# A change to a kernel

A Trainium2 kernel in raw Bass. Each change is traced through the code before it is run; then its result is given, and at the end why.

## The inputs

From the reference program:

~~~python
kernel_name = 'mk_flamingo_gated_d2_seqx_r8_2a051a'
~~~

The reference program's inputs, by name, type and shape:

~~~text
x: float32 [64, 128, 128]
ctx_1024: float32 [64, 77, 128]
mask_BxS2_bf1: bool [64, 77]
g_xattn: float32 [2]
g_ffn: float32 [2]
L0_xattn_Wq: float32 [128, 1024]
L0_xattn_Wk: float32 [128, 1024]
L0_xattn_Wv: float32 [128, 1024]
L0_xattn_Wo: float32 [1024, 128]
L0_xattn_bo: float32 [128]
L0_ffn_W_in: float32 [128, 512]
L0_ffn_b_in: float32 [512]
L0_ffn_W_out: float32 [512, 128]
L0_ffn_b_out: float32 [128]
L1_xattn_Wq: float32 [1024, 128]
L1_xattn_Wkv: float32 [2048, 128]
L1_xattn_Wout: float32 [128, 1024]
L1_xattn_b_out: float32 [128]
L1_ffn_W_fc: float32 [512, 128]
L1_ffn_W_proj: float32 [128, 512]
~~~

## The kernel

This version passes the check below. Parts that the changes do not touch are left out, as marked.

~~~python
from contextlib import ExitStack
import concourse.bass as bass
import concourse.mybir as mybir
F32 = mybir.dt.float32
F32R = mybir.dt.float32r
BF16 = mybir.dt.bfloat16
U8 = mybir.dt.uint8
ALU = mybir.AluOpType
ACT = mybir.ActivationFunctionType
X_AXIS = mybir.AxisListType.X
BATCH, QUERIES, KEYS, CH = 64, 128, 77, 128
HEADS, HEAD_DIM, FF = 16, 64, 512
INNER = HEADS * HEAD_DIM
GROUP = 4
GROUPS = BATCH // GROUP
PAIR = 2 * GROUP
HK = HEADS * KEYS
CHUNKS = -(-HK // 128)
# ... lines 19 to 25 stand in the diff
TAIL = KEYS - TILE_KEYS * (TILES - 1)
OCTET = PAIR * KEYS
QUARTERS = 4
BLOCKS = TILES * QUARTERS
PLAN = [3, 3, 3, 3, 3, 3, 2, 0]
RING = 6
VRING = 3
CTX = 4
# ... lines 34 to 37 left out
MASKED = 2.0 ** 100
STEPS, BETA, THRESHOLD = 5, 0.9, 1.0
def wait(engine, sem, value):
    if not isinstance(value, int) or value > 0:
        engine.wait_ge(sem, value)
# ... lines 43 to 56 left out
def context_buffers(nc, s, layer):
    c = {"C": s.enter_context(nc.sbuf_tensor(f"C_{layer}", [KEYPAD, CTX, GROUP, CH], F32)),
         "Chi": s.enter_context(nc.sbuf_tensor(f"Chi_{layer}", [128, CTX, KEYCOLS], F32R)),
         "Clo": s.enter_context(nc.sbuf_tensor(f"Clo_{layer}", [128, CTX, KEYCOLS], F32R)),
         "Vhi": s.enter_context(nc.sbuf_tensor(f"Vhi_{layer}", [128, 2, OCTET], F32R)),
         "Vlo": s.enter_context(nc.sbuf_tensor(f"Vlo_{layer}", [128, 2, OCTET], F32R))}
# ... lines 63 to 74 left out
def by_key(x, width):
    return x[:, 0:GROUP * width].rearrange("p (b k) -> p b k", k=width)[:, :, 0:KEYS]
def context_hi(nc, c, bank, g):
    nc.scalar.activation(by_key(c["Chi"][:, g % CTX, :], KEYS), by_key(bank, KEYPAD), ACT.Copy).then_inc(c["chi_out"], 1)
def context_lo(nc, c, bank, g):
    nc.vector.tensor_tensor(by_key(c["Clo"][:, g % CTX, :], KEYS), by_key(bank, KEYPAD),
                            by_key(c["Chi"][:, g % CTX, :], KEYS).bitcast(F32), ALU.subtract).then_inc(c["clo_out"], 1)
def tile_context(nc, pool, c, g):
# ... lines 83 to 85 left out
    for whole, tiled in ((c["Chi"], c["Vhi"]), (c["Clo"], c["Vlo"])):
        rows = by_key(whole[:, g % CTX, :], KEYS).bitcast(F32)
# ... lines 88 to 95 left out
def fold_weights(nc, p, layer, w, loaded, ctx, ctx_dram, ffn=None):
    names = ["q", "k", "v", "o"]
    turn = [n for n in names if n in w["turn"]]
    with ExitStack() as tmp:
# ... lines 100 to 102 left out
        gcol = tmp.enter_context(nc.sbuf_tensor(f"gcol{layer}", [128, 1], F32))
        borow = tmp.enter_context(nc.sbuf_tensor(f"borow{layer}", [128, CH], F32))
        banks = [tmp.enter_context(nc.psum_tensor(f"fold_bank{layer}_{i}", [128, 4, 128], F32)) for i in range(4)]
        ctx_banks = [tmp.enter_context(nc.psum_tensor(f"ctx_bank{layer}_{i}", [128, 512], F32)) for i in range(2)]
# ... lines 107 to 112 stand in the diff
        if layer == 0:
            wi = tmp.enter_context(nc.sbuf_tensor("wi", [128, FF], F32))
            wr = tmp.enter_context(nc.sbuf_tensor("wr", [128, FC, 128], F32))
            wq = tmp.enter_context(nc.sbuf_tensor("wq", [128, FC, 128], BF16))
# ... lines 117 to 122 left out
            p["spent"] += [n.num for n in (f_in, f_out, f_turned, f_back, f_step, padded, *sem.values())]
# ... lines 124 to 126 left out
        def _(sp):
            if layer == 0:
# ... lines 129 to 137 stand in the diff
                    sp.dma_start(p["X"][:, n * c:n * c + n, :],
                                 w["x"][n * c:n * c + n].rearrange("b q d -> q b d")).then_inc(p["x_in"][c], 16)
        @block.gpsimd
        def _(pool):
# ... lines 142 to 154 left out
        def _(pe):
# ... lines 156 to 196 left out
                    last.then_inc(sem["folded"], 1)
# ... lines 198 to 204 left out
            act.dma_start(gcol[:, :], w["gate"].partition_broadcast(128)).then_inc(sem["params_in"], 16)
            act.dma_start(borow[:, :], w["bias"].partition_broadcast(128)).then_inc(sem["params_in"], 16)
# ... lines 207 to 220 left out
                    act.wait_ge(sem["folded"], step + 1)
# ... lines 222 to 229 left out
            nc.scalar.activation(p["gate"][:, :], gcol[:, :], ACT.Tanh).then_inc(sem["gate_done"], 1)
        @block.vector
        def _(dve):
            for i in range(CTX):
                nc.vector.memset(ctx["C"][:, i, :, :], 0.0).then_inc(padded, 1)
            if layer == 0:
# ... lines 236 to 253 left out
                done(nc.vector.tensor_scalar(wq[:, :, :], wr[:, :, :], ROUND, None, ALU.subtract))
                for c in range(FC):
# ... lines 256 to 261 stand in the diff
                                        ALU.subtract).then_inc(centred, 1)
            for n, (hi, lo, scale) in enumerate(((p["Ahi"], p["Alo"], HEAD_DIM ** -0.5), (p["Bhi"], p["Blo"], 1.0))):
                if n == 1:
                    for g in range(2):
                        dve.wait_ge(ctx["chi_out"], g + 1)
# ... lines 267 to 276 left out
            for g in range(2, CTX):
                dve.wait_ge(ctx["chi_out"], g + 1)
# ... lines 279 to 281 left out
            nc.vector.tensor_scalar(p["gbias"][:, :], borow[:, :], p["gate"][:, 0:1], None, ALU.mult)
            if layer == 0:
                dve.wait_ge(f_back, 1)
# ... lines 285 to 291 stand in the diff
        def ps(name, shape):
            return s.enter_context(nc.psum_tensor(f"{name}_{layer}", shape, F32))
        def sem(name):
            handle = s.enter_context(nc.semaphore(f"{name}_{layer}"))
            if layer == 0:
# ... lines 297 to 311 stand in the diff
        VE = sb("VE", [128, GROUP])
        RS = sb("RS", [128, GROUP])
# ... lines 314 to 322 stand in the diff
        pO = ps("pO", [128, 512])
        first_banks = pP + pS[0:2]
# ... lines 325 to 364 stand in the diff
                sp.dma_start(p["values"][octet % 2, t, 2 * q:2 * q + 2, 0:rows, :].rearrange("h p c -> p h c"),
                             ST[0:rows, v % RING, :].rearrange("p (h c) -> p h c", c=2 * CH)).then_inc(sent[v % RING], 16)
            def fetch(t):
                octet, b = t // PAIR, t % PAIR
                if b == 0:
                    for i in range(RING):
                        sp.wait_ge(sent[i], 16 * sends((octet + 1) * BLOCKS, i))
                wait(sp, out_ready, t - VRING + 1)
                for n in range(TILES):
# ... lines 374 to 390 stand in the diff
            fetch(0)
            for t in range(BATCH):
                group, n = t // GROUP, MADE[t]
# ... lines 394 to 405 stand in the diff
                        sp.wait_ge(v_in[last % VRING], 16 * TILES * (last // VRING + 1))
                for kind, v in products(t):
                    n += 1
# ... lines 409 to 414 stand in the diff
        def _(pe):
            def turn_x(g):
                pe.wait_ge(xn_done, g + 1)
                if layer == 1:
                    pe.wait_ge(one_done, 1)
                for b in range(GROUP):
                    last = nc.tensor.transpose(pO[:, b * 128:b * 128 + 128], XN[:, b, :], p["ident"][:, :])
                last.then_inc(xt_turned, 1)
            def make_keys(bank, g, head):
                out, hi, lo = bank[:, 0:KEYCOLS], Chi[:, g % CTX, :], Clo[:, g % CTX, :]
                nc.tensor.matmul(out, p["Ahi"][:, head, :], hi, start=True, stop=False)
                nc.tensor.matmul(out, p["Alo"][:, head, :], hi, start=False, stop=False)
                return nc.tensor.matmul(out, p["Ahi"][:, head, :], lo, start=False, stop=True)
            def make_values(bank, v):
                octet, t, q = v // BLOCKS, v % BLOCKS // QUARTERS, v % QUARTERS
                rows = tile_rows(t)
                out = bank[0:rows, :]
                hi, lo = (c[:, octet % 2, 128 * t:128 * t + rows] for c in (Vhi, Vlo))
                bhi, blo = (p[n][:, 4 * q:4 * q + 4, :].rearrange("p h c -> p (h c)") for n in ("Bhi", "Blo"))
                nc.tensor.matmul(out, hi, bhi, start=True, stop=False)
                nc.tensor.matmul(out, hi, blo, start=False, stop=False)
                return nc.tensor.matmul(out, lo, bhi, start=False, stop=True)
# ... lines 437 to 452 stand in the diff
                nxt = cur and group + 1 < GROUPS
                todo = products(t) if cur else []
                def produce(j):
                    if j < len(todo):
# ... lines 457 to 462 stand in the diff
                                pe.wait_ge(clo_out, group + 2)
                            make_keys(pP[m % 2], group + 1, which).then_inc(made, 1)
                        else:
                            if t % PAIR == 0:
                                pe.wait_ge(tiled, 8 * (which // BLOCKS + 1))
                            make_values(pP[m % 2], which).then_inc(made, 1)
# ... lines 469 to 484 stand in the diff
                    return n, hh, 256 * n + rows * hh, rows
                def turn_probs(n):
# ... lines 487 to 494 left out
                    for c in range(c0, c1):
                        _, _, start, rows = chunk(c)
# ... lines 497 to 499 left out
                def weigh(n):
# ... lines 501 to 507 left out
                    for c in range(c0, c1):
                        tile, hh, _, rows = chunk(c)
                        last = nc.tensor.matmul(pO[:, 0:CH], PT[0:rows, c, :],
                                                V[(t - 1) % VRING][0:rows, tile, CH * hh:CH * hh + CH],
# ... lines 512 to 522 stand in the diff
                if b == 3 and cur and group + CTX < GROUPS:
# ... lines 524 to 569 stand in the diff
                nxt = cur and group + 1 < GROUPS
                todo = products(t) if cur else []
                def produced(j):
# ... lines 573 to 590 stand in the diff
                        c0, c1 = BANKS3[n]
                        rows = 128 if n < 2 else 8 * TAIL
                        act.wait_ge(p_turned, (t - 1) * 3 + n + 1)
                        if n == 0:
# ... lines 595 to 629 stand in the diff
                last.then_inc(bn_done, 1)
# ... lines 631 to 644 left out
            def statistics_after(g):
                rows = slice(g * GROUP, (g + 1) * GROUP)
# ... lines 647 to 658 left out
                if layer == 1:
                    nc.vector.tensor_scalar(p["rs"][:, rows], MV2[:, :, 1], EPS, None, ALU.add).then_inc(ve2_done, 1)
            if layer == 0:
# ... lines 662 to 721 stand in the diff
                    normalise(group + 1)
# ... lines 723 to 736 stand in the diff
            for t in range(BATCH + 1):
                if layer == 0 and t == PAIR - 1:
                    for c in range(1, 4):
                        dve.wait_ge(p["x_in"][c], 16)
# ... lines 741 to 748 stand in the diff
                nc.gpsimd.tensor_tensor(RS[:, :], VE[:, :], p["half"][:, 0:GROUP], ALU.pow).then_inc(rs_done, 1)
            def add_bias(g):
                pool.wait_ge(xn_done, g + 1)
# ... lines 752 to 757 stand in the diff
                out = PN[t % 2][:, HEADS * k0:HEADS * k1]
# ... lines 759 to 765 left out
                nc.gpsimd.tensor_tensor(out, e, scale, ALU.mult).then_inc(prob_ready, 1)
            def deviation_after(g):
                rows = slice(g * GROUP, (g + 1) * GROUP)
                pool.wait_ge(ve2_done, g + 1)
# ... lines 770 to 775 stand in the diff
                if b == 0 and nxt:
                    inverse_deviation(group + 1)
                if b == 2 and nxt:
                    add_bias(group + 1)
                if b == 3 and group + CTX < GROUPS:
# ... lines 781 to 788 stand in the diff
                    deviation_after(group - 1)
            if layer == 1:
                deviation_after(GROUPS - 1)
def quantised_ffn(nc, p, w, next_w, next_loaded, spiking):
    with ExitStack() as s:
        def sb(name, shape, dt=F32):
            return s.enter_context(nc.sbuf_tensor(name, shape, dt))
        def sem(name):
            return s.enter_context(nc.semaphore(name))
# ... lines 798 to 804 left out
        gate = sb("gate_f0", [128, 1])
# ... lines 806 to 818 left out
        with ExitStack() as q:
            gcol = q.enter_context(nc.sbuf_tensor("gcol_f0", [128, 1], F32))
# ... lines 821 to 828 left out
            pP = q.enter_context(nc.psum_tensor("pP", [128, 512], F32))
# ... lines 830 to 838 left out
            def _(sp):
# ... lines 840 to 847 left out
            def _(act):
                act.wait_ge(d["g"], 16)
                nc.scalar.activation(gate[:, :], gcol[:, :], ACT.Tanh).then_inc(tanh, 1)
# ... lines 851 to 853 left out
                nc.scalar.activation(spiking["Fhi"][:, :], pF[:, :], ACT.Copy).then_inc(s_hi, 1)
# ... lines 855 to 860 stand in the diff
            @block.tensor
            def _(pe):
# ... lines 863 to 876 left out
            def _(dve):
                count = [0]
# ... lines 879 to 983 left out
                def low(g, half):
                    dve.wait_ge(hi_out, g + 1)
                    if not isinstance(g, int) or g >= 2:
                        dve.wait_ge(up_ready, (g - 1) * FC)
                    nc.vector.tensor_tensor(LO[half][:, :], pX[half][:, :], HI[half][:, :],
                                            ALU.subtract).then_inc(lo_out, 1)
# ... lines 990 to 1108 left out
        def sb(name, shape, dt=F32):
            return s.enter_context(nc.sbuf_tensor("s_" + name, shape, dt))
        def ps(name, shape):
            return s.enter_context(nc.psum_tensor("s_" + name, shape, F32))
        def sem(name):
            return s.enter_context(nc.semaphore("s_" + name))
        Fhi, Flo, WP = w["Fhi"], w["Flo"], w["WP"]
        gcol, gate = sb("gcol", [128, 1]), sb("gate", [128, 1])
# ... lines 1117 to 1132 left out
        xc_done, xn_done, xt_turned, xhi_out, xlo_out = (sem(n) for n in (
            "xc_done", "xn_done", "xt_turned", "xhi_out", "xlo_out"))
# ... lines 1135 to 1194 left out
            def count(g, half, i):
                wait(pe, o_ready, g)
                pe.wait_ge(spiked[half], (i + 1) * STEPS)
                for k in range(STEPS):
                    last = nc.tensor.matmul(pC[:, :], p["identb"][:, :], SPK[:, half, k, :], start=k == 0,
                                            stop=k == LATER)
                last.then_inc(counted, 1)
# ... lines 1202 to 1219 left out
            def x_hi(g, half):
                act.wait_ge(xt_turned, g + 1)
                if has(g, -2):
                    act.wait_ge(up_ready, (g - 1) * FC)
                nc.scalar.activation(Xhi[half][:, :], pX[:, :], ACT.Copy).then_inc(xhi_out, 1)
# ... lines 1225 to 1257 left out
            def x_lo(g, half):
                dve.wait_ge(xhi_out, g + 1)
                if has(g, -2):
                    dve.wait_ge(up_ready, (g - 1) * FC)
                nc.vector.tensor_tensor(Xlo[half][:, :], pX[:, :], Xhi[half][:, :].bitcast(F32),
                                        ALU.subtract).then_inc(xlo_out, 1)
# ... lines 1264 to 1344 left out
def program(nc, a, out):
    with ExitStack() as s:
        def sb(name, shape, dt=F32):
            return s.enter_context(nc.sbuf_tensor(name, shape, dt))
        p = {
            "X": sb("X", [128, BATCH, CH]), "ident": sb("ident", [128, 128]), "identb": sb("identb", [128, 128], BF16),
            "ones": sb("ones", [1, 128]), "tick": sb("tick", [128, 1]), "rs": sb("rs_after", [128, BATCH]), "onesb": sb("onesb", [1, 128], BF16), "half": sb("half", [128, GROUP]),
            "gate": sb("gate", [128, 1]), "gbias": sb("gbias", [128, CH]), "mv": sb("mv", [128, BATCH, 2]),
            "rowmax": sb("rowmax", [128, BATCH]), "rowmin": sb("rowmin", [128, BATCH]),
            "x_in": [s.enter_context(nc.semaphore(f"x_in{c}")) for c in range(4)],
            "stored": [s.enter_context(nc.semaphore(f"stored{i}")) for i in range(2)],
            "const": s.enter_context(nc.semaphore("const")),
        }
        p["work"] = sb("work", [128, 4 * INNER])
# ... lines 1359 to 1375 stand in the diff
        with ExitStack() as f:
            ffn = {"W_in": a["L0_ffn_W_in"], "b_in": a["L0_ffn_b_in"], "W_out": a["L0_ffn_W_out"],
                   "b_out": a["L0_ffn_b_out"], "gate": a["g_ffn"][0:1],
# ... lines 1379 to 1387 stand in the diff
    import concourse.bacc as _bacc
# ... lines 1389 to 1392 left out
    for name, value in inputs.items():
# ... lines 1394 to 1402 left out
~~~

## The check

Each version is built for the chip and then run in the instruction-level simulator with its race detector on. The run must end, and the outputs must be finite and agree with the reference within bounds. A version can fail by a data race, a semaphore race, a deadlock, NaN or inf, wrong values, a read of memory that it has not written, or a refusal by the build. The simulator fills memory that was never written with NaN and refuses most reads of bytes that still belong to an earlier tile.

## Change 1, to the kernel above

~~~diff
--- before.py
+++ after.py
@@ -19,7 +19,9 @@
 LAST = HK - 128 * (CHUNKS - 1)
 KEYCOLS = GROUP * KEYS
 KEYPAD = KEYS + 1
-UNITS = [(0, 6), (6, 12), (12, 16)]
+UNITS = [(4 * u, 4 * u + 4) for u in range(4)]
+SCORES = len(UNITS)
+HALF = KEYPAD // 2
 BANKS3 = [(0, 4), (4, 8), (8, CHUNKS)]
 TILE_KEYS = 16
 TILES = -(-KEYS // TILE_KEYS)
@@ -107,6 +109,9 @@
         padded = tmp.enter_context(nc.semaphore(f"padded_{layer}"))
         if layer == 1:
             centred = tmp.enter_context(nc.semaphore("centred"))
+            m_in, bias_made = tmp.enter_context(nc.semaphore("m_in")), tmp.enter_context(nc.semaphore("bias_made"))
+            M8 = tmp.enter_context(nc.sbuf_tensor("M8", [BATCH, KEYS], U8))
+            MB = tmp.enter_context(nc.sbuf_tensor("MB", [BATCH, 4, KEYS], F32))
         sem = {n: tmp.enter_context(nc.semaphore(f"{n}_{layer}")) for n in
                ("params_in", "turned", "turned_out", "folded", "hi_done",
                 "lo_done", "gate_done")}
@@ -129,9 +134,15 @@
                 sp.dma_start(wi[:, :], ffn["W_in"]).then_inc(f_in, 16)
                 sp.dma_start(ffn["WOUT"][:, :, :], ffn["W_out"].rearrange("(c p) n -> p c n", p=128)).then_inc(f_out, 16)
                 load_weights(sp, p, w, loaded)
+            if layer == 1:
+                sp.dma_start(M8[:, :], w["mask"].rearrange("o (b k) -> (o b) k", k=KEYS)).then_inc(m_in, 16)
             sp.wait_ge(padded, CTX)
             for g in range(CTX):
                 load_context(sp, ctx, ctx_dram, g)
+            if layer == 1:
+                sp.wait_ge(bias_made, 1)
+                sp.dma_start(p["bias"], MB[:, :, :].rearrange("b h k -> b (h k)")).then_inc(p["bias_sent"], 16)
+                sp.wait_ge(p["bias_sent"], 16)
             if layer == 0:
                 for c in range(4):
                     n = BATCH // 4
@@ -256,6 +267,9 @@
                     nc.vector.tensor_scalar(WOUT[:, c, :], WOUT[:, c, :], ROUND, inv[:, 1, c:c + 1],
                                             ALU.subtract, ALU.mult)
             if layer == 1:
+                dve.wait_ge(m_in, 16)
+                nc.vector.tensor_scalar(MB[:, :, :], M8[:, :].unsqueeze(1).to_broadcast([BATCH, 4, KEYS]), MASKED, -MASKED,
+                                        ALU.mult, ALU.add).then_inc(bias_made, 1)
                 dve.wait_ge(loaded["q"], 16)
                 body = hd["q"][:, :, 0:CH - 1]
                 nc.vector.tensor_tensor(body, body, hd["q"][:, :, CH - 1:CH].to_broadcast([128, INNER_CHUNKS, CH - 1]),
@@ -285,7 +299,7 @@
                 nc.vector.tensor_copy(ffn["WIN"][:, :], pB[:, :])
 def tile_rows(t):
     return 128 if t < TILES - 1 else PAIR * TAIL
-def attention(nc, p, layer, ctx, ctx_dram, mask_dram):
+def attention(nc, p, layer, ctx, ctx_dram):
     with ExitStack() as s:
         def sb(name, shape, dt=F32):
             return s.enter_context(nc.sbuf_tensor(f"{name}_{layer}", shape, dt))
@@ -297,15 +311,17 @@
                 p["spent"].append(handle.num)
             return handle
         Chi, Clo, Vhi, Vlo = ctx["Chi"], ctx["Clo"], ctx["Vhi"], ctx["Vlo"]
-        G = sb("G", [128, 2, GROUP, HEADS, KEYS])
+        Ghi = sb("Ghi", [128, GROUP, 4, 4 * KEYS], F32R)
+        Glo = sb("Glo", [128, GROUP, 4, 4 * KEYS], F32R)
         ST = sb("ST", [128, RING, 512])
         V = [p["work"][:, TILES * 2 * CH * i:TILES * 2 * CH * (i + 1)].rearrange("p (t c) -> p t c", c=2 * CH)
              for i in range(VRING)]
         PT = sb("PT", [128, CHUNKS, QUERIES])
-        E = [sb(f"E{i}", [128, HEADS, KEYS]) for i in range(2)]
+        E = [sb(f"E{i}", [128, HEADS, KEYPAD]) for i in range(2)]
         PN = [sb(f"PN{i}", [128, HK]) for i in range(2)]
         XN = sb("XN", [128, GROUP, CH])
-        XT = sb("XT", [128, 2, GROUP, QUERIES])
+        XThi = sb("XThi", [128, 2, GROUP, QUERIES], F32R)
+        XTlo = sb("XTlo", [128, 2, GROUP, QUERIES], F32R)
         BN = sb("BN", [128, GROUP, 6])
         MV = sb("MV", [128, GROUP, 2])
         MV2 = sb("MV2", [128, GROUP, 2])
@@ -314,9 +330,6 @@
         MX = sb("MX", [128, HEADS])
         SM = sb("SM", [128, HEADS])
         RC = sb("RC", [128, 2, HEADS])
-        if layer == 1:
-            M8 = sb("M8", [1, 2, KEYCOLS], U8)
-            MB = sb("MB", [1, 2, KEYCOLS])
         pS = [ps(f"pS{u}", [128, 512]) for u in range(3)]
         pP = [ps(f"pP{i}", [128, 512]) for i in range(2)]
         pT = [ps(f"pT{i}", [128, 4, 128]) for i in range(2)]
@@ -325,40 +338,44 @@
         live = CH if layer == 0 else CH - 1
         c_in, ct_turned, chi_out, clo_out, tiled = (ctx[n] for n in ("c_in", "ct_turned", "chi_out", "clo_out", "tiled"))
         if layer == 1:
-            m_in, bias_ready = [sem("m_in0"), sem("m_in1")], sem("bias_ready")
-            bias_in, one_done = [sem("bias_in0"), sem("bias_in1")], sem("one_done")
+            bias_in, one_done, zero_done = [sem(f"bias_in{q}") for q in range(4)], sem("one_done"), sem("zero_done")
         score_ready, max_done, shifted, exp_done = sem("score_ready"), sem("max_done"), sem("shifted"), sem("exp_done")
-        sum_done, recip_done, prob_ready = sem("sum_done"), sem("recip_done"), sem("prob_ready")
-        made, made_out, first_made = sem("made"), sem("made_out"), sem("first_made")
+        half_done, sum_done, recip_done, prob_ready = sem("half_done"), sem("sum_done"), sem("recip_done"), sem("prob_ready")
+        made, made_out, lo_out = sem("made"), sem("made_out"), sem("lo_out")
+        first_made, first_hi, first_lo = sem("first_made"), sem("first_hi"), sem("first_lo")
         first_out = [sem("first_out0"), sem("first_out1")]
         sent = [sem(f"sent{i}") for i in range(RING)]
         v_in = [sem(f"v_in{i}") for i in range(VRING)]
         p_turned, p_out = sem("p_turned"), sem("p_out")
         out_ready, x_done, xb_done = sem("out_ready"), sem("x_done"), sem("xb_done")
         bn_done, mv_done, ve_done, rs_done, xn_done = sem("bn_done"), sem("mv_done"), sem("ve_done"), sem("rs_done"), sem("xn_done")
-        xt_turned, xt_out = sem("xt_turned"), sem("xt_out")
+        xt_turned, xhi_out, xlo_out = sem("xt_turned"), sem("xhi_out"), sem("xlo_out")
         bn2_done, mv2_done, ve2_done = sem("bn2_done"), sem("mv2_done"), sem("ve2_done")
         block = s.enter_context(nc.Block())
-        FIRST = BLOCKS + HEADS
         OCTETS = BATCH // PAIR
         def products(t):
             keys = [("key", (t % GROUP) * 4 + j) for j in range(4)] if t // GROUP + 1 < GROUPS else []
             octet, n = t // PAIR + 1, t % PAIR
             start = octet * BLOCKS + sum(PLAN[:n])
             values = [("value", start + j) for j in range(PLAN[n])] if octet < OCTETS else []
-            out = []
-            for j in range(4):
-                out += keys[j:j + 1] + values[j:j + 1]
-            return out
+            return values + keys
+        KINDS = [kind for t in range(BATCH) for kind, _ in products(t)]
         MADE = [0]
         for t in range(BATCH):
             MADE.append(MADE[-1] + len(products(t)))
+        def keys_to(m):
+            return KINDS[:m].count("key")
+        def step_cells(tile, g, quarter):
+            return tile[:, :, quarter, :] if g % 2 == 0 else tile[:, quarter, :, :]
+        def cell(tile, g, b, quarter):
+            return tile[:, b, quarter, :] if g % 2 == 0 else tile[:, quarter, b, :]
+        def head_rows(tile, g, head):
+            h = head % 4
+            return step_cells(tile, g, head // 4)[0:live, :, KEYS * h:KEYS * h + KEYS]
         def sends(n, i):
             return sum(1 for v in range(n) if v % RING == i)
         @block.sync
         def _(sp):
-            def load_mask(g):
-                sp.dma_start(M8[0:1, g % 2, :], mask_dram[0:1, g * KEYCOLS:(g + 1) * KEYCOLS]).then_inc(m_in[g % 2], 16)
             def send(v):
                 octet, t, q = v // BLOCKS, v % BLOCKS // QUARTERS, v % QUARTERS
                 rows = tile_rows(t)
@@ -374,17 +391,12 @@
                     keys = TILE_KEYS if n < TILES - 1 else TAIL
                     sp.dma_start(V[t % VRING][0:8 * keys, n, :], p["values"][octet % 2, n, :, b * keys:(b + 1) * keys, :]
                                  ).then_inc(v_in[t % VRING], 16)
-            def place_mask(g):
-                sp.wait_ge(bias_ready, g + 1)
-                for b in range(GROUP):
-                    sp.dma_start(G[CH - 1:CH, g % 2, b, :, :],
-                                 MB[0:1, g % 2, b * KEYS:(b + 1) * KEYS].unsqueeze(1).to_broadcast([1, HEADS, KEYS])
-                                 ).then_inc(bias_in[g % 2], 16)
+            def place_bias(g, quarter):
+                sp.dma_start(step_cells(Ghi, g, quarter)[CH - 1:CH, :, :].bitcast(F32),
+                             p["bias"][g * GROUP:(g + 1) * GROUP, :].unsqueeze(0)).then_inc(bias_in[quarter], 16)
             if layer == 1:
-                load_mask(0)
-                load_mask(1)
-                place_mask(0)
-                place_mask(1)
+                for quarter in range(4):
+                    place_bias(0, quarter)
             for v in range(BLOCKS):
                 sp.wait_ge(first_out[v % 2], v // 2 + 1)
                 send(v)
@@ -394,12 +406,6 @@
                 if t % GROUP == 0 and group + CTX < GROUPS:
                     sp.wait_ge(ct_turned, group + 1)
                     load_context(sp, ctx, ctx_dram, group + CTX)
-                if layer == 1 and t % GROUP == 0 and 1 <= group < GROUPS - 1:
-                    sp.wait_ge(bias_ready, group)
-                    load_mask(group + 1)
-                if layer == 1 and t % GROUP == 1 and 1 <= group < GROUPS - 1:
-                    sp.wait_ge(score_ready, group * 3 * GROUP)
-                    place_mask(group + 1)
                 if t % PAIR == 0 and t // PAIR >= 1:
                     for back in range(VRING):
                         last = t - 1 - back
@@ -409,6 +415,9 @@
                     if kind == "value":
                         sp.wait_ge(made_out, n)
                         send(v)
+                if layer == 1 and group + 1 < GROUPS:
+                    sp.wait_ge(score_ready, SCORES * (t + 1))
+                    place_bias(group + 1, t % GROUP)
                 if t + 1 < BATCH:
                     fetch(t + 1)
         @block.tensor
@@ -437,16 +446,17 @@
             pe.wait_ge(tiled, 4 * CTX)
             pe.wait_ge(chi_out, CTX)
             pe.wait_ge(clo_out, CTX)
-            for n in range(FIRST):
-                if n == BLOCKS:
-                    turn_x(0)
+            for n in range(BLOCKS):
                 wait(pe, first_out[n % 2], n // 2 - 1)
-                if n < BLOCKS:
-                    make_values(first_banks[n % 4], n).then_inc(first_made, 1)
+                make_values(first_banks[n % 4], n).then_inc(first_made, 1)
+            turn_x(0)
+            for h in range(HEADS):
+                if h < 4:
+                    pe.wait_ge(first_out[h % 2], (BLOCKS + h) // 2 - 1)
                 else:
-                    make_keys(first_banks[n % 4], 0, n - BLOCKS).then_inc(first_made, 1)
-            for i in range(2):
-                pe.wait_ge(first_out[i], FIRST // 2)
+                    pe.wait_ge(first_lo, h - 3)
+                make_keys(first_banks[h % 4], 0, h).then_inc(first_made, 1)
+            pe.wait_ge(first_lo, HEADS)
             def slot(t):
                 half, b, group = (t // GROUP) % 2, t % GROUP, t // GROUP
                 cur, prev = t < BATCH, t >= 1
@@ -457,6 +467,8 @@
                         kind, which = todo[j]
                         m = MADE[t] + j
                         wait(pe, made_out, m - 1)
+                        if m >= 2 and KINDS[m - 2] == "key":
+                            pe.wait_ge(lo_out, keys_to(m - 1))
                         if kind == "key":
                             if b == 0:
                                 pe.wait_ge(chi_out, group + 2)
@@ -469,16 +481,19 @@
                 def scores(u):
                     if not cur:
                         return
-                    if u == 0 and b == 0:
-                        pe.wait_ge(xt_out, group + 1)
-                        wait(pe, made_out, MADE[t])
-                    wait(pe, shifted, (t - 1) * 3 + u + 1)
-                    h0, h1 = UNITS[u]
-                    out = pS[u][:, 0:(h1 - h0) * KEYS]
-                    if layer == 1 and u == 0 and b == 0:
-                        pe.wait_ge(bias_in[half], 16 * GROUP * (group // 2 + 1))
-                    nc.tensor.matmul(out, XT[:, half, b, :], G[:, half, b, h0:h1, :].rearrange("p h k -> p (h k)"),
-                                     start=True, stop=True).then_inc(score_ready, 1)
+                    n = SCORES * t + u
+                    if b == 0:
+                        pe.wait_ge(xhi_out, group + 1)
+                        pe.wait_ge(xlo_out, group + 1)
+                        wait(pe, lo_out, HEADS * (group - 1) + 4 * (u + 1))
+                        if layer == 1:
+                            pe.wait_ge(bias_in[u], 16 * (group + 1))
+                    wait(pe, shifted, n - 2)
+                    out = pS[n % 3][:, 0:4 * KEYS]
+                    hi, lo = cell(Ghi, group, b, u), cell(Glo, group, b, u)
+                    nc.tensor.matmul(out, XThi[:, half, b, :], hi, start=True, stop=False)
+                    nc.tensor.matmul(out, XThi[:, half, b, :], lo, start=False, stop=False)
+                    nc.tensor.matmul(out, XTlo[:, half, b, :], hi, start=False, stop=True).then_inc(score_ready, 1)
                 def chunk(c):
                     n, hh = c // 2, c % 2
                     rows = 128 if n < TILES - 1 else 8 * TAIL
@@ -512,11 +527,13 @@
                                                 start=c == 0, stop=c == CHUNKS - 1)
                     if n == 2:
                         last.then_inc(out_ready, 1)
-                produce(0)
-                produce(1)
+                values = sum(1 for kind, _ in todo if kind == "value")
                 scores(0)
-                produce(2)
+                if values > 0:
+                    produce(0)
                 scores(1)
+                if values > 1:
+                    produce(1)
                 if b == 2 and nxt:
                     wait(pe, x_done, t - 1)
                     turn_x(group + 1)
@@ -524,46 +541,51 @@
                     wait(pe, x_done, t - 1)
                     pe.wait_ge(c_in[group % CTX], 16 * (group // CTX + 2))
                     turn_context(nc, p, ctx, pO, group + CTX)
-                produce(3)
                 scores(2)
-                produce(4)
+                if values > 2:
+                    produce(2)
+                if values == 0:
+                    produce(0)
+                scores(3)
+                if values > 0:
+                    produce(values)
                 turn_probs(0)
-                produce(5)
+                produce(values + 1)
                 turn_probs(1)
-                produce(6)
+                produce(values + 2)
                 if prev:
                     if b == 2 and nxt:
-                        pe.wait_ge(xt_out, group + 2)
+                        pe.wait_ge(xhi_out, group + 2)
+                        pe.wait_ge(xlo_out, group + 2)
                     if b == 3 and cur and group + CTX < GROUPS:
                         pe.wait_ge(chi_out, group + CTX + 1)
                         pe.wait_ge(clo_out, group + CTX + 1)
                 weigh(0)
                 turn_probs(2)
+                produce(values + 3)
                 weigh(1)
                 weigh(2)
             for t in range(BATCH + 1):
                 slot(t)
         @block.scalar
         def _(act):
-            def x_out(g):
+            def x_hi(g):
                 act.wait_ge(xt_turned, g + 1)
-                nc.scalar.activation(XT[:, g % 2, :, :].rearrange("p b q -> p (b q)"), pO[:, :],
-                                     ACT.Copy).then_inc(xt_out, 1)
-            def keys_out(bank, g, head):
-                return nc.scalar.activation(G[0:live, g % 2, :, head, :],
-                                            bank[0:live, 0:KEYCOLS].rearrange("p (b k) -> p b k", k=KEYS), ACT.Copy)
+                nc.scalar.activation(XThi[:, g % 2, :, :].rearrange("p b q -> p (b q)"), pO[:, :],
+                                     ACT.Copy).then_inc(xhi_out, 1)
+            def keys_hi(bank, g, head):
+                return nc.scalar.activation(head_rows(Ghi, g, head), by_key(bank[0:live, :], KEYS), ACT.Copy)
             def values_out(bank, v):
                 rows = tile_rows(v % BLOCKS // QUARTERS)
                 wait(act, sent[v % RING], 16 * (v // RING))
                 return nc.scalar.activation(ST[0:rows, v % RING, :], bank[0:rows, :], ACT.Copy)
-            for n in range(0, FIRST, 2):
-                if n == BLOCKS:
-                    x_out(0)
+            for n in range(0, BLOCKS, 2):
                 act.wait_ge(first_made, n + 1)
-                if n < BLOCKS:
-                    values_out(first_banks[n % 4], n).then_inc(first_out[0], 1)
-                else:
-                    keys_out(first_banks[n % 4], 0, n - BLOCKS).then_inc(first_out[0], 1)
+                values_out(first_banks[n % 4], n).then_inc(first_out[0], 1)
+            x_hi(0)
+            for h in range(HEADS):
+                act.wait_ge(first_made, BLOCKS + h + 1)
+                keys_hi(first_banks[h % 4], 0, h).then_inc(first_hi, 1)
             def slot(t):
                 b, group = t % GROUP, t // GROUP
                 cur, prev = t < BATCH, t >= 1
@@ -573,18 +595,17 @@
                     if j < len(todo):
                         kind, which = todo[j]
                         m = MADE[t] + j
-                        if b == 0 and j == 0:
-                            wait(act, score_ready, t * 3)
                         act.wait_ge(made, m + 1)
                         if kind == "key":
-                            keys_out(pP[m % 2], group + 1, which).then_inc(made_out, 1)
+                            act.wait_ge(score_ready, SCORES * (t + 1))
+                            keys_hi(pP[m % 2], group + 1, which).then_inc(made_out, 1)
                         else:
                             values_out(pP[m % 2], which).then_inc(made_out, 1)
                 def exps(u):
                     if cur:
                         h0, h1 = UNITS[u]
-                        act.wait_ge(shifted, t * 3 + u + 1)
-                        e = E[t % 2][:, h0:h1, :]
+                        act.wait_ge(shifted, t * SCORES + u + 1)
+                        e = E[t % 2][:, h0:h1, 0:KEYS]
                         nc.scalar.activation(e, e, ACT.Exp).then_inc(exp_done, 1)
                 def probs_out(n):
                     if prev:
@@ -595,35 +616,34 @@
                             wait(act, out_ready, t - 1)
                         nc.scalar.activation(PT[0:rows, c0:c1, :], pT[n % 2][0:rows, 0:c1 - c0, :],
                                              ACT.Copy).then_inc(p_out, 1)
-                produced(0)
-                produced(1)
-                produced(2)
+                values = sum(1 for kind, _ in todo if kind == "value")
+                if values > 0:
+                    produced(0)
                 exps(0)
+                if values > 1:
+                    produced(1)
                 if b == 2 and nxt:
-                    x_out(group + 1)
+                    x_hi(group + 1)
                 if b == 3 and cur and group + CTX < GROUPS:
                     act.wait_ge(ct_turned, group + CTX + 1)
                     act.wait_ge(tiled, 4 * (group + 1))
                     context_hi(nc, ctx, pO, group + CTX)
-                produced(3)
                 exps(1)
-                produced(4)
+                if values > 2:
+                    produced(2)
+                produced(values)
+                exps(2)
                 probs_out(0)
-                produced(5)
-                exps(2)
+                produced(values + 1)
+                exps(3)
                 probs_out(1)
-                produced(6)
+                produced(values + 2)
                 probs_out(2)
+                produced(values + 3)
             for t in range(BATCH + 1):
                 slot(t)
         @block.vector
         def _(dve):
-            def mask_bias(g):
-                dve.wait_ge(m_in[g % 2], 16 * (g // 2 + 1))
-                if g >= 2:
-                    dve.wait_ge(bias_in[g % 2], 16 * GROUP * (g // 2))
-                nc.vector.tensor_scalar(MB[0:1, g % 2, :], M8[0:1, g % 2, :], MASKED, -MASKED,
-                                        ALU.mult, ALU.add).then_inc(bias_ready, 1)
             def statistics(g):
                 for b in range(GROUP):
                     last = nc.vector.bn_stats(BN[:, b, :], p["X"][:, g * GROUP + b, :])
@@ -662,60 +682,74 @@
                 dve.wait_ge(p["x_in"][0], 16)
             else:
                 nc.vector.memset(XN[:, :, live:CH], 1.0).then_inc(one_done, 1)
+            for e in E:
+                nc.vector.memset(e[:, :, KEYS:KEYPAD], 0.0)
             statistics(0)
             normalise(0)
+            def x_lo(g):
+                dve.wait_ge(xhi_out, g + 1)
+                nc.vector.tensor_tensor(XTlo[:, g % 2, :, :].rearrange("p b q -> p (b q)"), pO[:, :],
+                                        XThi[:, g % 2, :, :].rearrange("p b q -> p (b q)").bitcast(F32),
+                                        ALU.subtract).then_inc(xlo_out, 1)
+            def keys_lo(bank, g, head):
+                return nc.vector.tensor_tensor(head_rows(Glo, g, head), by_key(bank[0:live, :], KEYS),
+                                               head_rows(Ghi, g, head).bitcast(F32), ALU.subtract)
+            for n in range(1, BLOCKS, 2):
+                dve.wait_ge(first_made, n + 1)
+                rows = tile_rows(n // QUARTERS)
+                wait(dve, sent[n % RING], 16 * (n // RING))
+                nc.vector.tensor_copy(ST[0:rows, n % RING, :], first_banks[n % 4][0:rows, :]).then_inc(first_out[1], 1)
+            x_lo(0)
             if layer == 1:
-                mask_bias(0)
-                mask_bias(1)
-            for n in range(1, FIRST, 2):
-                dve.wait_ge(first_made, n + 1)
-                bank = first_banks[n % 4]
-                if n < BLOCKS:
-                    rows = tile_rows(n // QUARTERS)
-                    wait(dve, sent[n % RING], 16 * (n // RING))
-                    nc.vector.tensor_copy(ST[0:rows, n % RING, :], bank[0:rows, :]).then_inc(first_out[1], 1)
-                else:
-                    nc.vector.tensor_copy(G[0:live, 0, :, n - BLOCKS, :],
-                                          bank[0:live, 0:KEYCOLS].rearrange("p (b k) -> p b k", k=KEYS)
-                                          ).then_inc(first_out[1], 1)
+                dve.wait_ge(zero_done, 1)
+            for h in range(HEADS):
+                dve.wait_ge(first_hi, h + 1)
+                keys_lo(first_banks[h % 4], 0, h).then_inc(first_lo, 1)
             def slot(t):
                 b, group = t % GROUP, t // GROUP
                 cur = t < BATCH
                 nxt = cur and group + 1 < GROUPS
+                todo = products(t) if cur else []
+                values = sum(1 for kind, _ in todo if kind == "value")
                 def row_max(u):
                     if cur:
                         h0, h1 = UNITS[u]
-                        dve.wait_ge(score_ready, t * 3 + u + 1)
+                        n = t * SCORES + u
+                        dve.wait_ge(score_ready, n + 1)
                         nc.vector.tensor_reduce(MX[:, h0:h1],
-                                                pS[u][:, 0:(h1 - h0) * KEYS].rearrange("p (h k) -> p h k", k=KEYS),
+                                                pS[n % 3][:, 0:(h1 - h0) * KEYS].rearrange("p (h k) -> p h k", k=KEYS),
                                                 X_AXIS, ALU.max).then_inc(max_done, 1)
                 def shift(u):
                     if cur:
                         h0, h1 = UNITS[u]
+                        n = t * SCORES + u
                         if u == 0:
                             wait(dve, prob_ready, (t - 1) * 3)
-                        dve.wait_ge(max_done, t * 3 + u + 1)
-                        nc.vector.tensor_tensor(E[t % 2][:, h0:h1, :],
-                                                pS[u][:, 0:(h1 - h0) * KEYS].rearrange("p (h k) -> p h k", k=KEYS),
+                        dve.wait_ge(max_done, n + 1)
+                        nc.vector.tensor_tensor(E[t % 2][:, h0:h1, 0:KEYS],
+                                                pS[n % 3][:, 0:(h1 - h0) * KEYS].rearrange("p (h k) -> p h k", k=KEYS),
                                                 MX[:, h0:h1].unsqueeze(2).to_broadcast([128, h1 - h0, KEYS]),
                                                 ALU.subtract).then_inc(shifted, 1)
+                def low(j):
+                    if values + j < len(todo):
+                        m = MADE[t] + values + j
+                        dve.wait_ge(made_out, m + 1)
+                        keys_lo(pP[m % 2], group + 1, todo[values + j][1]).then_inc(lo_out, 1)
+                def total():
+                    if cur:
+                        dve.wait_ge(half_done, t + 1)
+                        nc.vector.tensor_reduce(SM[:, :], PN[t % 2][:, 0:HEADS * HALF].rearrange("p (h k) -> p h k", k=HALF),
+                                                X_AXIS, ALU.add).then_inc(sum_done, 1)
+                        dve.wait_ge(sum_done, t + 1)
+                        nc.vector.reciprocal(RC[:, t % 2, :], SM[:, :]).then_inc(recip_done, 1)
                 def residual(n):
                     dve.wait_ge(out_ready, n + 1)
                     dve.wait_ge(xb_done, n // GROUP + 1)
                     row = p["X"][:, n, :]
                     nc.vector.scalar_tensor_tensor(out=row, in0=pO[:, 0:CH], scalar=p["gate"][:, 0:1], in1=row,
                                                    op0=ALU.mult, op1=ALU.add).then_inc(x_done, 1)
-                row_max(0)
                 if t >= 2:
                     residual(t - 2)
-                shift(0)
-                row_max(1)
-                shift(1)
-                if b == 3 and cur and group + CTX < GROUPS:
-                    dve.wait_ge(chi_out, group + CTX + 1)
-                    context_lo(nc, ctx, pO, group + CTX)
-                row_max(2)
-                shift(2)
                 if b == 0 and nxt:
                     statistics(group + 1)
                 if b == 1 and nxt:
@@ -723,14 +757,25 @@
                 if b == 2 and t >= GROUP and cur:
                     dve.wait_ge(x_done, group * GROUP)
                     statistics_after(group - 1)
-                if b == 3 and cur and layer == 1 and group + 2 < GROUPS:
-                    mask_bias(group + 2)
-                if cur:
-                    dve.wait_ge(exp_done, (t + 1) * 3)
-                    nc.vector.tensor_reduce(SM[:, :], E[t % 2][:, :, :], X_AXIS, ALU.add).then_inc(sum_done, 1)
-                    dve.wait_ge(sum_done, t + 1)
-                    nc.vector.reciprocal(RC[:, t % 2, :], SM[:, :]).then_inc(recip_done, 1)
-                else:
+                row_max(0)
+                shift(0)
+                row_max(1)
+                shift(1)
+                if b == 2 and nxt:
+                    x_lo(group + 1)
+                if b == 3 and cur and group + CTX < GROUPS:
+                    dve.wait_ge(chi_out, group + CTX + 1)
+                    context_lo(nc, ctx, pO, group + CTX)
+                row_max(2)
+                shift(2)
+                row_max(3)
+                shift(3)
+                low(0)
+                low(1)
+                low(2)
+                total()
+                low(3)
+                if not cur:
                     residual(BATCH - 1)
                     dve.wait_ge(x_done, BATCH)
                     statistics_after(GROUPS - 1)
@@ -741,8 +786,6 @@
                 slot(t)
         @block.gpsimd
         def _(pool):
-            if layer == 1:
-                nc.gpsimd.sem_clear(range(min(p["spent"]), max(p["spent"]) + 1))
             def inverse_deviation(g):
                 pool.wait_ge(ve_done, g + 1)
                 wait(pool, xn_done, g)
@@ -752,6 +795,11 @@
                 rows = p["X"][:, g * GROUP:(g + 1) * GROUP, :]
                 nc.gpsimd.tensor_tensor(rows, rows, p["gbias"][:, :].unsqueeze(1).to_broadcast([128, GROUP, CH]),
                                         ALU.add).then_inc(xb_done, 1)
+            def halves(t):
+                pool.wait_ge(exp_done, SCORES * (t + 1))
+                wait(pool, p_turned, (t - 1) * 3)
+                nc.gpsimd.tensor_tensor(PN[t % 2][:, 0:HEADS * HALF].rearrange("p (h k) -> p h k", k=HALF),
+                                        E[t % 2][:, :, 0:HALF], E[t % 2][:, :, HALF:KEYPAD], ALU.add).then_inc(half_done, 1)
             def normalise(t, n):
                 k0, k1 = ((0, 32), (32, 64), (64, KEYS))[n]
                 e = E[t % 2][:, :, k0:k1]
@@ -770,6 +818,10 @@
                 nc.gpsimd.tensor_tensor(p["rs"][:, rows], p["rs"][:, rows], p["half"][:, 0:GROUP], ALU.pow)
             inverse_deviation(0)
             add_bias(0)
+            if layer == 1:
+                pool.wait_ge(xb_done, 1)
+                nc.gpsimd.memset(Glo[96:CH, :, :, :].bitcast(F32), 0.0).then_inc(zero_done, 1)
+                pool.wait_ge(zero_done, 1)
             for t in range(BATCH):
                 b, group = t % GROUP, t // GROUP
                 nxt = group + 1 < GROUPS
@@ -781,8 +833,8 @@
                     later = (group + CTX) // 2
                     wait(pool, made, MADE[PAIR * (later - 2)])
                     tile_context(nc, pool, ctx, group + CTX)
+                halves(t)
                 pool.wait_ge(recip_done, t + 1)
-                wait(pool, p_turned, (t - 1) * 3)
                 for n in range(3):
                     normalise(t, n)
                 if layer == 1 and b == 2 and group >= 1:
@@ -855,6 +907,7 @@
                 nc.scalar.activation(spiking["WP"][:, :, :].rearrange("p c d -> p (c d)"), pP[:, :], ACT.Copy)
             @block.gpsimd
             def _(pool):
+                nc.gpsimd.sem_clear(range(min(p["spent"]), max(p["spent"]) + 1))
                 pool.wait_ge(step, 3)
                 for g in range(2):
                     normalise(pool, g, g)
@@ -1359,17 +1412,20 @@
         w = ({"q": a["L0_xattn_Wq"], "k": a["L0_xattn_Wk"], "v": a["L0_xattn_Wv"], "o": a["L0_xattn_Wo"],
               "turn": "qkv", "bias": a["L0_xattn_bo"], "gate": a["g_xattn"][0:1], "x": a["x"]},
              {"q": a["L1_xattn_Wq"], "k": a["L1_xattn_Wkv"][0:INNER], "v": a["L1_xattn_Wkv"][INNER:2 * INNER],
-              "o": a["L1_xattn_Wout"], "turn": "o", "bias": a["L1_xattn_b_out"], "gate": a["g_xattn"][1:2]})
+              "o": a["L1_xattn_Wout"], "turn": "o", "bias": a["L1_xattn_b_out"], "gate": a["g_xattn"][1:2],
+              "mask": a["mask_BxS2_bf1"]})
         loaded = [{n: s.enter_context(nc.semaphore(f"w_{n}_{layer}")) for n in "qkvo"} for layer in range(2)]
         p["spent"] = []
+        p["bias"] = nc.dram_tensor("bias", (BATCH, 4 * KEYS), F32, kind="Internal").ap()
+        p["bias_sent"] = s.enter_context(nc.semaphore("bias_sent"))
         p["values"] = nc.dram_tensor("values", (2, TILES, HEADS // 2, 128, 2 * CH), F32, kind="Internal").ap()
-        def folded(layer, mask, ffn=None):
+        def folded(layer, ffn=None):
             with ExitStack() as f:
                 for n in ("Ahi", "Alo", "Bhi", "Blo"):
                     p[n] = f.enter_context(nc.sbuf_tensor(f"{n}{layer}", [128, HEADS, 128], F32R))
                 ctx = context_buffers(nc, f, layer)
                 fold_weights(nc, p, layer, w[layer], loaded[layer], ctx, a["ctx_1024"], ffn)
-                attention(nc, p, layer, ctx, a["ctx_1024"], mask)
+                attention(nc, p, layer, ctx, a["ctx_1024"])
         spiking = {"W_fc": a["L1_ffn_W_fc"], "W_proj": a["L1_ffn_W_proj"], "gate": a["g_ffn"][1:2],
                    "Fhi": sb("Fhi", [128, FF], F32R), "Flo": sb("Flo", [128, FF], F32R),
                    "WP": sb("WP", [128, FC, CH])}
@@ -1379,9 +1435,9 @@
                    "WIN": f.enter_context(nc.sbuf_tensor("WIN", [128, FF], BF16)),
                    "WOUT": f.enter_context(nc.sbuf_tensor("WOUT", [128, FC, CH], F32)),
                    "inv": f.enter_context(nc.sbuf_tensor("inv", [128, 2, FC], F32))}
-            folded(0, None, ffn)
+            folded(0, ffn)
             quantised_ffn(nc, p, ffn, w[1], loaded[1], spiking)
-        folded(1, a["mask_BxS2_bf1"])
+        folded(1)
         spiking_ffn(nc, p, spiking, out)
 def kernel(**inputs):
     import numpy as _np
~~~

### Trace

1. Hunks in order.
- Constants: UNITS becomes four units of 4 heads, SCORES=4, HALF=39.
- Fold, layer 1: new `m_in`, `bias_made`, M8 [64,77] u8 and MB [64,4,77]. SP loads the mask, DVE makes the bias, and SP stores it to DRAM `bias` under `bias_sent`.
- Attention buffers: G becomes Ghi/Glo (F32R, single-buffered), XT becomes XThi/XTlo, E is padded to 78, and the old M8/MB go.
- Semaphores: `lo_out`, `first_hi`, `first_lo`, `half_done`, `xhi_out`, `xlo_out`, `zero_done` and four `bias_in`.
- `products` puts values first. SP gets `place_bias`.
- PE: the prologue is split, `produce` gains a lo wait, and scores take three matmuls over pS[n%3].
- ACT: x_hi and keys_hi. DVE: x_lo, keys_lo, low and total. Pool: halves and the Glo memset.
- `sem_clear` moves to `quantised_ffn`, and `folded` loses its mask argument.

2. Space, in bytes per partition, layer 0.
- The dict tiles give 36120, work 16384, Fhi/Flo/WP 6144, WIN/WOUT/inv 3104, A/B 32768 and context 8192+4×4928=27904. Subtotal: 122424.
- Attention: Ghi+Glo 39424, ST 12288, PT 5120, E 9984, PN 9856, XN 2048, XThi+XTlo 8192, small tiles 448. Total: 209784.
- The Trainium skill gives 224 KiB less 16 KiB of scratch, which is about 208 KiB. About 3000 bytes remain. Layer 1 drops 3104 more. PSUM stays at 3+2+2+1=8 banks.

3. Bias path. SP loads M8, and DVE waits `m_in` 16, writes MB and increments `bias_made`. SP waits it, stores, and waits `bias_sent` 16 before the block ends, so freeing MB is covered. The value is mask·2^100−2^100, so 0 or −2^100. Could SP and DVE deadlock? DVE's padded memsets come before its `m_in` wait, and SP issues the mask load before `wait_ge(padded, CTX)`. No cycle.

4. Does single-buffered Ghi lose cells still needed? In slot t (group g, batch b) heads 4b..4b+3 of g+1 are written, so quarter=b. For g even, scores of batch b read `tile[:, b, u, :]`, and g+1 is odd and writes `tile[:, b, :, :]`: exactly those cells. For g odd, reads are `tile[:, u, b, :]` and writes `tile[:, :, b, :]`. Writers wait `score_ready >= SCORES*(t+1)`: ACT in `produced`, SP before `place_bias`. DVE has waited row_max(3) at 4t+4. Closed.

5. Layout. `head_rows` gives [live,4,77], matching `by_key(bank, KEYS)`. The bias destination [1,4,308] matches the source rows. ACT writes rows 0:127 and the DMA writes row 127, so there is no overlap. `bias_in[u]` is 16 for group 0 and 16(group+1) later. Only one DMA per semaphore is in flight, because PE consumes the last before the `score_ready` that SP waits for.

6. Row 127 of Glo: who writes it? Pool memsets Glo[96:128] and increments `zero_done`, and DVE waits that before any keys_lo, then writes 0:127. PE waits `first_lo` 16, which follows. XTlo row 127 is 1−1=0, so 0·(−2^100) is finite. Start partition 96 with 32 rows is a quadrant. XN's ones are ordered by `one_done`.

7. Prologue banks. BLOCKS=20. Head 0 uses bank 0, last used by n=16, and waits first_out[0]≥9, which n=16 gives. Head 1 waits 9 on first_out[1] (n=17), and heads 2 and 3 wait 10 (n=18, 19). Head 4 waits first_lo≥1 and head 15 waits 12, for head 11. Then `first_lo` 16 frees pP and pS. For the heads DVE reads a bank only after `first_hi`, so ACT and DVE do not meet there.

8. Produce order, PE against ACT.
- values=3: PE makes 0,1,2 and then 3..6, and ACT takes the same.
- values=2 (t=6): 0,1 and then 2..5.
- values=0 (t=7): PE makes 0 before scores(3) and then 1,2,3, and ACT takes 0,1,2,3.
- t=60..63: none.
Bank reuse at m waits made_out≥m−1 and, where m−2 is a key, lo_out≥keys_to(m−1), which counts m−2. Sound across slot edges too, since KINDS is global.

9. Score banks. n=4t+u on pS[n%3] waits shifted≥n−2, so unit n−3 has been shifted. At t=0, n=3 waits 1. At t=63, n=255 waits 253. DVE uses the same n%3.

10. Is there a cycle within a slot? ACT's first key waits score_ready 4(t+1). PE scores(3) needs shift(0) of the slot and made_out and lo_out of earlier products, beside the slot's x, context and bias waits. Next, low(1) needs ACT to pass probs_out(0), hence turn_probs(0), hence prob_ready of t−1, hence recip_done from DVE slot t−1. low(2) needs produce(values+2), which needs low(0). `total` needs halves(t), hence exps(3), which comes before probs_out(1). produce(values+3) needs low(1), ahead of `total`. No cycle. In the steady state scores at b=0 wait lo_out ≥16(group−1)+4(u+1): group 1, u=3 gives 16, reached by low(3) of slot 3, and nothing in that slot needs PE's next one.

11. pO. At b=2 PE turns x after x_done≥t−1, and residual(t−2) now opens the DVE slot. ACT x_hi comes after exps(0). DVE x_lo comes after shift(1), waits xhi_out, and PE waits both before weigh(0). At b=3 context_hi/lo keep their waits. residual at slot start waits out_ready t−1 from the end of PE slot t−1, whose lo waits were met in DVE slot t−1.

12. Padded sum. Column 77 of E is memset on DVE before any shift, and halves waits exp_done, which descends from later DVE increments. 39+39 columns go to PN[0:624]. PN[t%2] was last turned for t−2, and the wait p_turned≥3(t−1) covers it. `total` reads after half_done, and normalise overwrites after recip_done. E reuse waits prob_ready 3(t−1), after the halves of t−2 on Pool. The added operands are all SBUF, legal for GpSimd.

13. Operand rules. keys_lo and x_lo each take one PSUM input and write SBUF. The bias DMA is F32 to F32 through bitcast, so HWDGE casts nothing. Row 127 holds 0 or a power of two, exact under any rounding. Whether the builder objects to F32-viewed writes into F32R tiles is not shown.

14. `sem_clear`. The range holds layer 0 fold and attention semaphores, whose users finished in earlier blocks. The last `sent` and `v_in` increments were waited by SP and PE. Could an FFN semaphore share a number? The allocator is hidden. The former place, inside layer 1 attention, worked if later handles got other numbers, and the FFN's are allocated sooner still. The removed mask waits go with their buffers.

15. Precision. hi·hi+hi·lo+lo·hi drops only lo·lo, as make_keys does.

16. Forecast: no fault is found. The riskiest access is the in-place overwrite of Ghi/Glo cells while scores are read, closed by `act.wait_ge(score_ready, SCORES * (t + 1))` and SP's same wait. What remains is the tight SBUF total and the moved clear. A pass is expected.

Verdict before the run: it passes the check (chance of passing: 80 in 100).

### Result

The version passed the check. It also gave the right result on a Trainium2 chip.

## Why change 1 passed

A near version failed with a semaphore race:

~~~text
SemaphoreRace: DVE (I-21738) increments semaphore 130:bn_done_1 from 0 to 1 but is not ordered after Pool (I-24361), which cleared it: on hardware the increment may land before that and be discarded.
~~~

From that version to this one:

~~~diff
--- before.py
+++ after.py
@@ -787,7 +787,4 @@
         @block.gpsimd
         def _(pool):
-            if layer == 1:
-                nc.gpsimd.sem_clear(range(min(p["spent"]), max(p["spent"]) + 1))
-                nc.gpsimd.memset(Glo[96:CH, :, :, :].bitcast(F32), 0.0).then_inc(zero_done, 1)
             def inverse_deviation(g):
                 pool.wait_ge(ve_done, g + 1)
@@ -822,4 +819,8 @@
             inverse_deviation(0)
             add_bias(0)
+            if layer == 1:
+                pool.wait_ge(xb_done, 1)
+                nc.gpsimd.memset(Glo[96:CH, :, :, :].bitcast(F32), 0.0).then_inc(zero_done, 1)
+                pool.wait_ge(zero_done, 1)
             for t in range(BATCH):
                 b, group = t % GROUP, t // GROUP
@@ -907,4 +908,5 @@
             @block.gpsimd
             def _(pool):
+                nc.gpsimd.sem_clear(range(min(p["spent"]), max(p["spent"]) + 1))
                 pool.wait_ge(step, 3)
                 for g in range(2):
~~~

The place most easily broken is the clear of spent semaphores. `nc.gpsimd.sem_clear(range(min(p["spent"]), max(p["spent"]) + 1))` zeroes a whole number range, so it is safe only when it is ordered with every increment in that range.

The near version kept it at the head of Pool in layer 1's attention. There the DVE's first `bn_done` increment, from `statistics(0)`, waits for nothing from Pool. The message names that pair: DVE raises `130:bn_done_1` from 0 to 1 unordered after Pool's clear, so on hardware the increment may be discarded. `bn_done_1` therefore lay inside the cleared range.

This version removes that clear and puts the same line at the head of the Pool body in `quantised_ffn`. That block runs after `folded(0, ffn)` and before `folded(1)`, so layer 1's fold and attention semaphores are not yet counting and the users of layer 0's are done. The message supplies the rule that a clear must be ordered with every increment it covers; the call order is in the code.

The passing kernel before the change also cleared inside layer 1's attention. Likely `bn_done_1` then had a number outside the range, and the change, which adds several semaphores, shifted it; the allocator is not printed. That the feed-forward block's own semaphores, `step` among them, escape the moved clear rests on the same unseen numbering and on the run.

The trace in hindsight. The forecast was right. Step 14 decided the case: it tied the old place to "later handles got other numbers", which the near run showed to be the weak point. It rested on the hidden allocator and left the question open, without the ordering argument that the move puts the clear before any layer 1 fold or attention semaphore counts. Step 16 then named the Ghi/Glo overwrite as riskiest, which step 4 closes soundly.

Recounted: 122424 and 209784 bytes, about 3000 left; waits 9, 9, 10, 10, 1 and 12 in the prologue; 1 and 253 for `shifted`.

Step 14's claim that PE waited the last `v_in` rests on left-out lines. The result settles the doubts on F32 views of F32R tiles, on space, and on feed-forward semaphores inside the cleared range.

To carry over. When a change adds semaphores or moves a ranged `sem_clear`, check that every semaphore whose number may fall in the range is idle there, and that its next increment is ordered after the clear, by a block boundary or a wait.
